# A change to a kernel

A Trainium2 kernel in raw Bass. Each change is traced through the code before it is run; then its result is given, and at the end why.

## The inputs

From the reference program:

~~~python
kernel_name = 'mk_gnn_resnorm_d2_gnn_r64_11d99d'
~~~

The reference program's inputs, by name, type and shape:

~~~text
x: float32 [50000, 256]
src: int32 [25000]
dst: int32 [25000]
edge_weight: float32 [25000]
node_vec: float32 [50000]
L0_gnn_W_mean: float32 [256, 256]
L0_gnn_b_mean: float32 [256]
L0_gnn_W_ego: float32 [256, 128]
L0_gnn_b_ego: float32 [128]
L0_gnn_W_nb: float32 [256, 128]
L0_gnn_b_nb: float32 [128]
L0_gnn_gate_weight: float32 []
L0_gnn_gate_bias: float32 []
L1_gnn_W1: float32 [4, 256, 256]
L1_gnn_b1: float32 [4, 256]
L1_gnn_W2: float32 [4, 256, 64]
L1_gnn_b2: float32 [4, 64]
L1_gnn_A1: float32 [4, 129, 129]
L1_gnn_ab1: float32 [4, 129]
L1_gnn_A2: float32 [4, 129, 1]
L1_gnn_ab2: float32 [4, 1]
~~~

## The kernel

This version passes the check below. Parts that the changes do not touch are left out, as marked.

~~~python
import numpy as np
import concourse.bass as bass
from concourse import mybir
from contextlib import ExitStack
F32, F32R, F16 = mybir.dt.float32, mybir.dt.float32r, mybir.dt.float16
BF16, I32 = mybir.dt.bfloat16, mybir.dt.int32
ALU, ACT = mybir.AluOpType, mybir.ActivationFunctionType
AX = mybir.AxisListType
P, D = 128, 256
HEADS, HID, FEAT = 4, 256, 64
ATT = 2 * FEAT + 1
EPS = 1e-5
HALF = 5
CHUNK = 4
class Steps:
    def __init__(self, eng, sem, base=0):
        self.eng, self.sem, self.base, self.n = eng, sem, base, 0
    def done(self, ins):
        ins.then_inc(self.sem, 1)
        self.n += 1
    def wait(self, back=0):
        self.eng.wait_ge(self.sem, self.base + (self.n - back))
# ... lines 23 to 34 left out
def skewed(eng, n, unroll, stages):
    def step(j, q):
        for fn, lag in stages:
            t = j * unroll + (q - lag)
            if not isinstance(t, int) or 0 <= t < n:
                fn(t, (q - lag) % unroll)
    rounds, left = n // unroll, n % unroll
    for j in range(min(2, rounds)):
        for q in range(unroll):
            step(j, q)
    if rounds > 2:
        with eng.Fori(2, rounds) as j:
            for q in range(unroll):
                step(j, q)
    for q in range(left + max(lag for _, lag in stages)):
        step(rounds, q)
def straight(n, unroll, stages):
    for k in range(n + max(lag for _, lag in stages)):
        for fn, lag in stages:
            if 0 <= k - lag < n:
                fn(k - lag, (k - lag) % unroll)
def after(t, k):
    return not isinstance(t, int) or t >= k
def row1(ap):
    return ap.unsqueeze(0)
def build(nc, x, src, dst, edge_weight, node_vec, W_mean, b_mean, W_ego, b_ego, W_nb, b_nb, gate_weight,
          gate_bias, W1, b1, W2, b2, A1, ab1, A2, ab2, out):
    N, E = x.shape[0], src.shape[0]
    NT = N // P
# ... lines 64 to 66 left out
    ET = EC + 1
# ... lines 68 to 70 left out
    with ExitStack() as ctx:
        def sb(n, s, d=F32):
            return ctx.enter_context(nc.sbuf_tensor(n, s, d))
        def sem(n):
            return ctx.enter_context(nc.semaphore(n))
        part = [ExitStack()]
        def tmp(n, s, d=F32):
            return part[0].enter_context(nc.sbuf_tensor(n, s, d))
# ... lines 79 to 81 left out
        bank = [ctx.enter_context(nc.psum_tensor(f"bank{i}", [P, 512], F32)) for i in range(8)]
        U = D + P
# ... lines 84 to 90 left out
        DIG = 256
        ident = sb("ident", [P, P])
        iota_d = sb("iota_d", [P, DIG], F16)
        iota_p = sb("iota_p", [P, 1])
        below = sb("below", [P, P])
        zero_row = sb("zero_row", [P, U])
        NB = 512
        AB = HEADS * ATT
        bias_all = sb("bias_all", [P, NB])
# ... lines 100 to 105 left out
        eps_c = sb("eps_c", [P, 1])
        b1c = sb("b1c", [P, 2 * HEADS])
# ... lines 108 to 113 left out
        ab2b = sb("ab2b", [P, HEADS])
# ... lines 115 to 120 left out
        head_end = sb("head_end", [P, ET])
        pad_neg = sb("pad_neg", [P, ET])
        head_n = sb("head_n", [P, 4])
# ... lines 124 to 133 stand in the diff
        row_r, row_nb = sb("row_r", [P, NT + 1]), sb("row_nb", [P, NT + 1])
        dig = sb("dig", [P, 2, ET])
        earlier16 = sb("earlier16", [P, P], F16)
        rest16 = sb("rest16", [P, P], F16)
        ones16 = sb("ones16", [P, P], F16)
        one_row = sb("one_row", [P, DIG])
        BASE = 1 << 15
        assert P * ET < BASE
        ident16 = sb("ident16", [P, P], F16)
# ... lines 143 to 153 left out
        CLEARS = 19
# ... lines 155 to 162 left out
        planes_ready, nibbles_counted, spread_ready, counted = (sem(n) for n in (
            "planes_ready nibbles_counted spread_ready counted").split())
        dve1 = sem("dve1")
# ... lines 166 to 172 stand in the diff
            def _(sp):
                n = [0]
                def load(dst_, src_):
                    sp.dma_start(dst_, src_).then_inc(in_sem, 16)
# ... lines 177 to 339 left out
        XB = 3
        X = [tmp(f"X{s}", [P, HALF, D]) for s in range(XB)]
        H = [tmp(f"H{s}", [P, HALF, U]) for s in range(2)]
        XR = 4
# ... lines 344 to 396 left out
        AC = 8
        acc = [tmp(f"acc{q}", [P, D]) for q in range(AC)]
        cn = [tmp(f"cn{q}", [P, U]) for q in range(RS)]
        AR = 4
# ... lines 401 to 416 left out
        NODE, PRODS = (1, 2, 3), (5, 6, 7)
# ... lines 418 to 427 left out
        with nc.Block() as block:
# ... lines 429 to 867 left out
            def _(pe):
                t_ = nc.tensor
                def turn(p):
                    if p:
                        pe.wait_ge(xt_copied, p)
                    for t in range(2 * p, min(2 * p + 2, NT + 1)):
                        h, k = t // HALF, t % HALF
                        if k == 0:
                            pe.wait_ge(x_in[h % XB], (h // XB + 1) * 16)
                        for c in range(2):
                            o = t % 2 * D + c * P
                            ins = t_.transpose(bank[0][:, o:o + P], X[h % XB][:, k, c * P:(c + 1) * P], ident[:, :])
                    ins.then_inc(xt_ready, 1)
# ... lines 881 to 955 left out
                def product_carry():
                    pe.wait_ge(turned_out, PAIRS + 1)
                    for c in range(2):
                        ins = t_.matmul(bank[6][:, 0:384], accT[0][:, 0, c * P:(c + 1) * P], w_nb[:, c, :],
# ... lines 960 to 981 left out
                for b in NODE:
                    ins = t_.matmul(bank[b][:, 0:384], ident[:, :], w_node[:, 0, :], start=True, stop=True)
# ... lines 984 to 989 left out
        US = ET // 2
# ... lines 991 to 993 left out
        u_x = [tmp(f"u_x{s}", [P, 4, D]) for s in range(2)]
        u_st = tmp("u_st", [P, 4, 6])
        u_mv = [tmp(f"u_mv{s}", [P, 4, 2]) for s in range(2)]
# ... lines 997 to 1004 stand in the diff
        w_most, w_least = tmp("w_most", [P, MB]), tmp("w_least", [P, MB])
        w_pow, w_up = tmp("w_pow", [P, MB], I32), tmp("w_up", [P, MB], I32)
        w_down = tmp("w_down", [P, MB])
        w_turned, up_ready, up_rows, rows_read, w1_scaled = (sem(n) for n in (
            "w1_turned w1_up_ready w1_up_rows w1_rows_read w1_scaled").split())
        hidT = [tmp(f"hidT{m}", [P, 512]) for m in range(8)]
# ... lines 1011 to 1016 left out
        h_in = [sem(f"h_in{s}") for s in range(2)]
        last_in, last_done = sem("last_in"), sem("last_done")
        OU, OLEFT = NT // OS, NT % OS
        assert OU == US - 1 and 0 < OLEFT < OS
        att = tmp("att", [P, AB])
        ajunk = tmp("ajunk", [P, AB])
        d_slot = tmp("d_slot", [P, 2, HEADS])
        u_full = sem("u_full")
# ... lines 1025 to 1037 stand in the diff
            def _(pool):
                g = nc.gpsimd
                def fetch(u, s):
                    if after(u, 2):
# ... lines 1042 to 1066 left out
                skewed(pool, US, 2, [(gate, 1), (fetch, 0)])
            @block.sync
            def _(sp):
                def keep_x(u, s):
# ... lines 1071 to 1076 stand in the diff
                                 feat[s][:, :, :]).then_inc(f_out[s], 16)
                def load_h(u, s):
                    if after(u, 2):
                        sp.wait_ge(o_done, u * OS - OS)
                    if isinstance(u, int) and u == OU:
                        sp.dma_start(h_row[s][:, 0:OLEFT, :], h_main[:, OU * OS:NT, 1, 0:D]).then_inc(h_in[s], 16)
                    else:
                        sp.dma_start(h_row[s][:, :, :], h_main[:, bass.ds(u * OS, OS), 1, 0:D]).then_inc(h_in[s], 16)
                def keep_o(u, s):
                    if isinstance(u, int) and u == OU:
                        sp.wait_ge(o_done, NT)
                        sp.dma_start(o_main[:, OU * OS:NT, :], o_row[s][:, 0:OLEFT, :]).then_inc(o_out[s], 16)
                    else:
# ... lines 1090 to 1096 stand in the diff
                    sp.wait_ge(o_out[s], US // 2 * 16)
                sp.wait_ge(last_done, 1)
                sp.dma_start(out[N - P:N], o_last[:, :]).then_inc(o_out[0], 16)
                sp.wait_ge(o_out[0], US // 2 * 16 + 16)
            @block.scalar
            def _(act):
                a = nc.scalar
                def root(u, s):
                    act.wait_ge(v_mv, u * 4 + 4)
                    a.activation(u_sd[:, :], u_mv[s][:, :, 1], ACT.Sqrt, bias=eps_c[:, 0:1]).then_inc(v_sd, 1)
# ... lines 1107 to 1130 stand in the diff
                    if after(u, 2):
                        act.wait_ge(a_ready, u * 2 - 2)
                        act.wait_ge(f_ready, u * 2 - 2)
                    for h in range(2):
                        a.activation(catT[s][:, k, h, :, :], bank[4 + k][:, h * 2 * P:(h + 1) * 2 * P]
                                     .rearrange("p (b e) -> p b e", b=2), ACT.Identity,
                                     bias=b2c[:, 2 * k + h:2 * k + h + 1]).then_inc(cat_ready, 1)
                def seed(u, b):
# ... lines 1139 to 1147 left out
                def seed_1(u, s):
# ... lines 1149 to 1151 left out
                def relu_2(u, s):
                    relu(u, 2)
                def relu_4(u, s):
                    relu(u, 4)
                def relu_6(u, s):
# ... lines 1157 to 1159 left out
                def features_1(u, s):
                    features(u, s, 1)
                def norm_o(u, s, k):
# ... lines 1163 to 1167 left out
                    if not left or k < OLEFT:
                        t = u * OS + k
                        a.activation(o_row[s][:, k, :], h_row[s][:, k, :], ACT.Identity, bias=row_nb[:, bass.ds(t, 1)],
                                     scale=row_r[:, bass.ds(t, 1)]).then_inc(o_done, 1)
# ... lines 1172 to 1175 left out
                def norm_o_2(u, s):
                    norm_o(u, s, 2)
                def norm_o_3(u, s):
                    norm_o(u, s, 3)
                act.wait_ge(last_in, 16)
# ... lines 1181 to 1189 stand in the diff
                def stat(u, s):
                    dve.wait_ge(u_gated, u + 1)
                    if after(u, 2):
                        dve.wait_ge(v_x, u * 4 - 4)
                    dve.sem_inc(dve_hop, 1)
# ... lines 1195 to 1203 left out
                def scale(u, s):
                    dve.wait_ge(v_sd, u + 1)
                    if after(u, 1):
                        dve.wait_ge(v_x, u * 4)
                    v.reciprocal(u_r[:, :], u_sd[:, :]).then_inc(v_r, 1)
                    dve.wait_ge(v_r, u + 1)
                    v.scalar_tensor_tensor(out=u_nb[:, :], in0=u_mv[s][:, :, 0], scalar=-1.0, in1=u_r[:, :],
# ... lines 1211 to 1224 stand in the diff
                        dve.wait_ge(f_out[s], (u - s) * 8)
                    at = FEAT + 32 * part
                    for e in range(4):
                        ins = v.transpose(feat[s][e * 32:(e + 1) * 32, :, :]
                                          .rearrange("p b (h f) -> p h b f", h=HEADS)[:, :, :, at - FEAT:at - FEAT + 32],
                                          catT[s][at:at + 32, :, :, :, e * 32:(e + 1) * 32]
                                          .rearrange("p k h b e -> p (k h) b e"))
                    ins.then_inc(f_ready, 1)
                def dots(u, s, b):
# ... lines 1234 to 1242 left out
                    for h in range(HEADS):
                        sl = slice(h * ATT, (h + 1) * ATT)
                        v.scalar_tensor_tensor(out=ajunk[:, sl], in0=att[:, sl], scalar=0.0, in1=a2b[:, sl],
                                               op0=ALU.max, op1=ALU.mult, accum_out=d_slot[:, b, h:h + 1])\
# ... lines 1247 to 1255 stand in the diff
                    relu(u, 3)
                def relu_5(u, s):
# ... lines 1258 to 1301 stand in the diff
                    dots(u, s, 1)
                st = Steps(dve, dve1, dve_at[0])
                def scale_w1():
# ... lines 1305 to 1329 left out
                    for i in range(2):
                        sl = slice(i * 512, (i + 1) * 512)
                        for c in range(2):
                            v.tensor_tensor(w1f[:, c, sl], w1f[:, c, sl], bank[i][:, :], ALU.mult)\
                                .then_inc(rows_read, 1)
                    dve.wait_ge(rows_read, 4)
                    st.done(v.tensor_copy(w1h[:, :, :], w1f[:, :, :]))
                    st.wait()
                    st.done(v.tensor_tensor(w1l[:, :, :], w1f[:, :, :], w1h[:, :, :], ALU.subtract))
# ... lines 1339 to 1373 stand in the diff
                def features(u, k):
                    if k == 0:
                        pe.wait_ge(act_hid, u * 4 + 4)
                        pe.wait_ge(dve_hid, u * 4 + 4)
                        if after(u, 1):
                            pe.wait_ge(cat_ready, u * 4)
                    for h in range(2):
                        for c in range(2):
                            m = 2 * (2 * k + h) + c
                            for side in range(2):
                                ins = t_.matmul(bank[4 + k][side * FEAT:(side + 1) * FEAT, h * 2 * P:(h + 1) * 2 * P],
# ... lines 1385 to 1387 left out
                def scores(u, s, b):
                    pe.wait_ge(cat_ready, u * 4 + 4)
                    pe.wait_ge(s_seeded, u * 4 + 2 * b + 2)
                    for k in range(2):
                        for h in range(2):
                            ins = t_.matmul(bank[6 + k][:, h * ATT:(h + 1) * ATT], catT[s][:, k, h, b, :],
# ... lines 1394 to 1406 left out
                def hidden_3_4(u, s):
                    hidden(u, s, 3)
                    hidden(u, s, 4)
                def hidden_5(u, s):
                    hidden(u, s, 5)
                def scores_1(u, s):
                    scores(u, s, 1)
                def hidden_6(u, s):
                    hidden(u, s, 6)
                def hidden_7(u, s):
                    hidden(u, s, 7)
                for k in range(2):
                    ins = t_.matmul(bank[6 + k][:, 0:AB // 2], ident[:, :], ab1b[:, 0:AB // 2], start=True, stop=True)
                ins.then_inc(opened_s, 1)
                for m in range(MB):
                    for c in range(2):
                        o = (2 * m + c) % 4 * P
                        ins = t_.transpose(bank[2 + m // 2][:, o:o + P], w1f[:, c, m * P:(m + 1) * P], ident[:, :])
                ins.then_inc(w_turned, 1)
                pe.wait_ge(up_ready, 1)
                for m in range(MB):
                    o = m % 4 * P
                    ins = t_.transpose(bank[m // 4][:, o:o + P],
# ... lines 1430 to 1493 stand in the diff
                def load(u, s):
                    if u >= RING:
                        sp.wait_ge(z_seeded, u - (RING - 1))
                        sp.wait_ge(val_ready, u - (RING - 1))
                    sp.dma_start(er[s][:, :, :], edge_tab[bass.ds(u * 2, 2)].rearrange("b p d -> p b d"))\
                        .then_inc(er_in[s], 16)
                straight(ET // 2, RING, [(load, 0)])
            @block.gpsimd
# ... lines 1502 to 1507 stand in the diff
                def put(t, q):
                    s = t // 2 % RING
                    pool.wait_ge(zo_ready, t + 1)
                    pool.sem_inc(pool_hop, 1)
                    g.indirect_dma_start(out=out, out_offset=bass.IndirectOffsetOnAxis(idx_s[:, t, 3:4], 0),
                                         in_=zo[s][:, q, :], in_offset=None, bounds_check=last,
# ... lines 1514 to 1516 left out
                g.indirect_dma_start(out=out, out_offset=bass.IndirectOffsetOnAxis(fix_i[:, 1:2], 0),
                                     in_=fix_o[:, :], in_offset=None, bounds_check=last, oob_is_err=False)\
                    .then_inc(fo_out, 16)
                for s in range(RING):
                    pool.wait_ge(zo_out[s], SLOTS[s] * 32 + IN0[s])
                pool.wait_ge(fo_out, 16)
# ... lines 1523 to 1533 stand in the diff
                        act.wait_ge(z_opened, 1)
                    a.activation(bank[Z0 + s][:, :].rearrange("p (b d) -> p b d", b=2), er[s][:, :, 0:D], ACT.Copy)\
                        .then_inc(z_seeded, 1)
                def choose(u, s):
                    if after(u, 2):
                        act.wait_ge(head_used, u * 2 - 2)
                    for k in range(2):
# ... lines 1541 to 1549 stand in the diff
                        act.wait_ge(zo_out[s], u // RING * 32 + IN0[s])
                    for k in range(2):
# ... lines 1552 to 1558 stand in the diff
                a.activation(fix_o[:, :], fix_z[:, :], ACT.Identity, bias=fix_s[:, 3:4], scale=fix_s[:, 2:3])\
                    .then_inc(fo_ready, 1)
            @block.vector
            def _(dve):
                v = nc.vector
                st = Steps(dve, dve1, dve_at[0])
# ... lines 1565 to 1612 stand in the diff
                    v.tensor_tensor(val[s][:, :, :].rearrange("p b (h f) -> p b h f", h=HEADS),
                                    er[s][:, :, D:2 * D].rearrange("p b (h f) -> p b h f", h=HEADS),
                                    wgt[:, bass.ds(u * 2, 2), :].unsqueeze(3).to_broadcast([P, 2, HEADS, FEAT]),
                                    ALU.mult).then_inc(val_ready, 1)
                def add(u, s):
                    dve.wait_ge(val_ready, u + 1)
# ... lines 1619 to 1627 left out
                def stat(u, s):
                    dve.wait_ge(z_ready, u + 1)
                    for k in range(2):
                        v.bn_stats(z_st[:, 2 * s + k, :], bank[Z0 + s][:, k * D:(k + 1) * D]).then_inc(zst, 1)
                def aggr(u, s):
                    dve.wait_ge(zst, u * 2 + 2)
# ... lines 1634 to 1639 stand in the diff
                        dve.wait_ge(zo_ready, 2 * (u - RING) + 2)
                    v.reciprocal(z_r[:, 2 * s:2 * s + 2], z_d[:, 2 * s:2 * s + 2]).then_inc(zr, 1)
                def shift(u, s):
                    dve.wait_ge(zr, u + 1)
                    v.scalar_tensor_tensor(out=z_b[:, 2 * s:2 * s + 2], in0=z_mv[:, 2 * s:2 * s + 2, 0], scalar=-1.0,
                                           in1=z_r[:, 2 * s:2 * s + 2], op0=ALU.mult, op1=ALU.mult).then_inc(znb, 1)
                def finish(u, s):
                    if u == ET // 2 - 1:
                        dve.wait_ge(agg_ready, ET)
                        v.tensor_tensor(tail[:, :].rearrange("p (h f) -> p h f", h=HEADS),
# ... lines 1650 to 1658 stand in the diff
                                        bank[0][:, 0:D].rearrange("p (h f) -> p h f", h=HEADS),
                                        fix_w[:, 2, :].unsqueeze(2).to_broadcast([P, HEADS, FEAT]), ALU.mult))
                st.wait()
                st.done(v.tensor_scalar(fix_w[:, 0, :], fix_w[:, 0, :], 1e-10, None, ALU.add))
# ... lines 1663 to 1678 left out
                st.done(v.reciprocal(fix_s[:, 2:3], fix_s[:, 1:2]))
                st.wait()
                v.scalar_tensor_tensor(out=fix_s[:, 3:4], in0=fix_mv[:, 0:1], scalar=-1.0, in1=fix_s[:, 2:3],
                                       op0=ALU.mult, op1=ALU.mult).then_inc(fnb, 1)
            @block.tensor
# ... lines 1684 to 1691 stand in the diff
                    pe.wait_ge(agg_ready, u * 2 + 2)
                    t_.matmul(bank[Z0 + s][:, :], ident[:, :], agg[s][:, :, :].rearrange("p b d -> p (b d)"),
                              start=False, stop=True, skip_group_check=True).then_inc(z_ready, 1)
                def heads(u, s):
                    for k in range(2):
                        pe.wait_ge(pick_ready, u * 2 + (k + 1))
# ... lines 1698 to 1729 left out
~~~

## The check

Each version is built for the chip and then run in the instruction-level simulator with its race detector on. The run must end, and the outputs must be finite and agree with the reference within bounds. A version can fail by a data race, a semaphore race, a deadlock, NaN or inf, wrong values, a read of memory that it has not written, or a refusal by the build. The simulator fills memory that was never written with NaN and refuses most reads of bytes that still belong to an earlier tile.

## Change 1, to the kernel above

~~~diff
--- before.py
+++ after.py
@@ -124,10 +124,6 @@
         fix_i = sb("fix_i", [P, 4], I32)
         earlier_same = sb("earlier_same", [P, P])
         score = sb("score", [P, ET, HEADS])
-        mx = sb("mx", [P, 2, HEADS])
-        mx_row = sb("mx_row", [P, 1])
-        mx_less = sb("mx_less", [P, HEADS])
-        table_try = sb("table_try", [P, 1])
         wgt = sb("wgt", [P, ET, HEADS])
         nv = sb("nv", [P, NT + 1])
         gates = sb("gates", [P, NT + 1, 3])
@@ -166,7 +162,7 @@
         dve_at = [0]
         act1 = sem("act1")
         act_hop = sem("act_hop")
-        pool_hop, dve_hop = sem("pool_hop"), sem("dve_hop")
+        pool_hop, dve_hop, sp_hop = sem("pool_hop"), sem("dve_hop"), sem("sp_hop")
         pc = [0]
         with nc.Block() as block:
             @block.sync
@@ -997,8 +993,11 @@
         u_sd = tmp("u_sd", [P, 4])
         u_r = tmp("u_r", [P, 4])
         u_nb = tmp("u_nb", [P, 4])
-        xh = [tmp(f"xh{s}", [P, 2, 512], F16) for s in range(2)]
-        xl = [tmp(f"xl{s}", [P, 2, 512], F16) for s in range(2)]
+        eh = [tmp(f"eh{s}", [P, 4 * D], F16) for s in range(2)]
+        el = tmp("el", [P, 4 * D], F16)
+        xh = [tmp(f"xh{s}", [P, 8, P], F16) for s in range(2)]
+        xl = [tmp(f"xl{s}", [P, 8, P], F16) for s in range(2)]
+        HB = (2, 3, 0, 1)
         MB = 2 * HEADS
         X_UP = float(1 << 11)
         TOP = 13
@@ -1025,13 +1024,13 @@
         u_in = [sem(f"u_in{s}") for s in range(2)]
         u_scaled, u_gated, u_sum = sem("u_scaled"), sem("u_gated"), sem("u_sum")
         opened_s, s_seeded = sem("scores_opened"), sem("scores_seeded")
-        names = ("v_stat v_mv v_sd v_r v_nb v_x t_ready t_high t_low w1_ready act_hid dve_hid w2_ready "
+        names = ("v_stat v_mv v_sd v_r v_nb v_x t_high t_low w1_ready act_hid dve_hid w2_ready "
                  "cat_ready f_ready a_ready at_read dots_done sc_done").split()
-        (v_stat, v_mv, v_sd, v_r, v_nb, v_x, t_ready, t_high, t_low, w1_ready, act_hid, dve_hid, w2_ready,
+        (v_stat, v_mv, v_sd, v_r, v_nb, v_x, t_high, t_low, w1_ready, act_hid, dve_hid, w2_ready,
          cat_ready, f_ready, a_ready, at_read, dots_done, sc_done) = (sem(n) for n in names)
-        mx_ready, mx_turned, mx_found, mx_spread = (sem(n) for n in (
-            "mx_ready mx_turned mx_found mx_spread").split())
         x_out = [sem(f"x_out{s}") for s in range(2)]
+        h_turned = [sem(f"h_turned{s}") for s in range(2)]
+        l_turned = [sem(f"l_turned{s}") for s in range(2)]
         f_out = [sem(f"f_out{s}") for s in range(2)]
         with nc.Block() as block:
             @block.gpsimd
@@ -1071,6 +1070,18 @@
                     sp.wait_ge(v_x, u * 4 + 4)
                     sp.dma_start(edge_tab[bass.ds(u * 2, 2), :, 0:D].rearrange("b p d -> p b d"),
                                  u_x[s][:, 0:2, :]).then_inc(x_out[s], 16)
+                def turn_h(u, s):
+                    sp.wait_ge(t_high, u + 1)
+                    if after(u, 2):
+                        sp.wait_ge(w1_ready, u * 8 - 8)
+                    sp.sem_inc(sp_hop, 1)
+                    sp.dma_start_transpose(xh[s][:, :, :], eh[s][:, :]).then_inc(h_turned[s], 16)
+                def turn_l(u, s):
+                    sp.wait_ge(t_low, u + 1)
+                    if after(u, 2):
+                        sp.wait_ge(w1_ready, u * 8 - 8)
+                    sp.sem_inc(sp_hop, 1)
+                    sp.dma_start_transpose(xl[s][:, :, :], el[:, :]).then_inc(l_turned[s], 16)
                 def keep_f(u, s):
                     sp.wait_ge(f_ready, u * 2 + 2)
                     sp.dma_start(edge_tab[bass.ds(u * 2, 2), :, D:2 * D].rearrange("b p d -> p b d"),
@@ -1090,7 +1101,7 @@
                         sp.wait_ge(o_done, u * OS + OS)
                         sp.dma_start(o_main[:, bass.ds(u * OS, OS), :], o_row[s][:, :, :]).then_inc(o_out[s], 16)
                 sp.dma_start(h_last[:, :], hc_tab[N - P:N, 1, 0:D]).then_inc(last_in, 16)
-                skewed(sp, US, 2, [(keep_f, 4), (keep_o, 4), (keep_x, 0), (load_h, 2)])
+                skewed(sp, US, 2, [(keep_o, 4), (turn_l, 1), (keep_f, 4), (keep_x, 0), (turn_h, 0), (load_h, 2)])
                 for s in range(2):
                     sp.wait_ge(x_out[s], US // 2 * 16)
                     sp.wait_ge(f_out[s], US // 2 * 16)
@@ -1107,24 +1118,24 @@
                 def norm(u, s):
                     act.wait_ge(v_nb, u + 1)
                     if after(u, 2):
-                        act.wait_ge(t_ready, u - 1)
+                        act.wait_ge(t_low, u - 1)
                         act.wait_ge(x_out[s], (u - s) * 8)
                     for k in range(4):
                         a.activation(u_x[s][:, k, :], u_h[s][:, k, :], ACT.Identity, bias=u_nb[:, k:k + 1],
                                      scale=u_r[:, k:k + 1]).then_inc(v_x, 1)
                 def high(u, s):
-                    act.wait_ge(t_ready, u + 1)
+                    act.wait_ge(v_x, u * 4 + 4)
                     if after(u, 2):
-                        act.wait_ge(w1_ready, u * 8 - 8)
-                    for c in range(2):
-                        a.activation(xh[s][:, c, :], bank[c][:, :], ACT.Copy, scale=X_UP).then_inc(t_high, 1)
+                        act.wait_ge(h_turned[s], (u - s) * 8)
+                    a.activation(eh[s][:, :], u_x[s][:, :, :].rearrange("p k d -> p (k d)"), ACT.Copy, scale=X_UP)\
+                        .then_inc(t_high, 1)
                 def relu(u, m):
                     act.wait_ge(w1_ready, u * 8 + (m + 1))
                     if m == 0 and isinstance(u, int) and u == 0:
                         act.wait_ge(w1_scaled, 1)
                     if m == 0 and after(u, 1):
                         act.wait_ge(w2_ready, u * 2)
-                    a.activation(hidT[m][:, :], bank[2 + m % 2][:, :], ACT.Relu, bias=b1c[:, m:m + 1])\
+                    a.activation(hidT[m][:, :], bank[HB[m % 4]][:, :], ACT.Relu, bias=b1c[:, m:m + 1])\
                         .then_inc(act_hid, 1)
                 def features(u, s, k):
                     act.wait_ge(w2_ready, u * 2 + (k + 1))
@@ -1181,9 +1192,8 @@
                 a.activation(o_last[:, :], h_last[:, :], ACT.Identity, bias=row_nb[:, NT:NT + 1],
                              scale=row_r[:, NT:NT + 1]).then_inc(last_done, 1)
                 skewed(act, US, 2, [(norm_o_0, 3), (norm_o_1, 3), (seed_0, 3), (features_0, 3), (relu_0, 2),
-                                    (features_1, 3), (root, 0), (relu_2, 2), (norm, 0), (relu_4, 2), (norm_o_2, 3),
-                                    (seed_1, 3), (high, 1), (norm_o_3, 3), (relu_6, 2)])
-                a.activation(table_try[:, :], zero_row[:, 0:1], ACT.Exp)
+                                    (features_1, 3), (root, 0), (relu_2, 2), (norm, 0), (relu_4, 2), (high, 0),
+                                    (norm_o_2, 3), (seed_1, 3), (norm_o_3, 3), (relu_6, 2)])
             @block.vector
             def _(dve):
                 v = nc.vector
@@ -1211,14 +1221,15 @@
                                            op0=ALU.mult, op1=ALU.mult).then_inc(v_nb, 1)
                 def relu(u, m):
                     dve.wait_ge(w1_ready, u * 8 + (m + 1))
-                    v.tensor_scalar(hidT[m][:, :], bank[2 + m % 2][:, :], b1c[:, m:m + 1], 0.0, ALU.add, ALU.max)\
+                    v.tensor_scalar(hidT[m][:, :], bank[HB[m % 4]][:, :], b1c[:, m:m + 1], 0.0, ALU.add, ALU.max)\
                         .then_inc(dve_hid, 1)
                 def low(u, s):
-                    for c in range(2):
-                        dve.wait_ge(t_high, u * 2 + (c + 1))
-                        v.scalar_tensor_tensor(out=xl[s][:, c, :], in0=bank[c][:, :], scalar=X_UP,
-                                               in1=xh[s][:, c, :], op0=ALU.mult, op1=ALU.subtract)\
-                            .then_inc(t_low, 1)
+                    dve.wait_ge(t_high, u + 1)
+                    if after(u, 1):
+                        dve.wait_ge(l_turned[1 - s], (u + s) * 8)
+                    v.scalar_tensor_tensor(out=el[:, :], in0=u_x[s][:, :, :].rearrange("p k d -> p (k d)"),
+                                           scalar=X_UP, in1=eh[s][:, :], op0=ALU.mult, op1=ALU.subtract)\
+                        .then_inc(t_low, 1)
                 def turn_feat(u, s, part):
                     dve.wait_ge(cat_ready, u * 4 + 4)
                     if after(u, 2) and part == 0:
@@ -1247,9 +1258,7 @@
                             .then_inc(dots_done, 1)
                     if b:
                         dve.wait_ge(dots_done, u * 8 + 8)
-                        v.tensor_tensor(score[:, bass.ds(u * 2, 2), :], d_slot[:, :, :],
-                                        ab2b[:, :].unsqueeze(1).to_broadcast([P, 2, HEADS]), ALU.add)\
-                            .then_inc(sc_done, 1)
+                        v.tensor_copy(score[:, bass.ds(u * 2, 2), :], d_slot[:, :, :]).then_inc(sc_done, 1)
                 def relu_1(u, s):
                     relu(u, 1)
                 def relu_3(u, s):
@@ -1258,44 +1267,10 @@
                     relu(u, 5)
                 def relu_7(u, s):
                     relu(u, 7)
-                def last(u):
-                    return isinstance(u, int) and u == US - 1
                 def feat_0(u, s):
                     turn_feat(u, s, 0)
                 def feat_1(u, s):
-                    if not last(u):
-                        turn_feat(u, s, 1)
-                def last_feat(u, s):
-                    if last(u):
-                        turn_feat(u, s, 1)
-                MANY = ET - 8
-                def leak(lo, hi):
-                    dve.wait_ge(sc_done, hi // 2)
-                    st.done(v.scalar_tensor_tensor(out=score[:, lo:hi, :], in0=score[:, lo:hi, :], scalar=0.2,
-                                                   in1=score[:, lo:hi, :], op0=ALU.mult, op1=ALU.max))
-                def mask(lo, hi):
-                    st.wait()
-                    st.done(v.tensor_tensor(score[:, lo:hi, :], score[:, lo:hi, :], pad_neg[:, lo:hi].unsqueeze(2)
-                                            .to_broadcast([P, hi - lo, HEADS]), ALU.add))
-                def most(lo, hi, k):
-                    st.wait()
-                    st.done(v.tensor_reduce(mx[:, k, :], score[:, lo:hi, :].rearrange("p t h -> p h t"), AX.X,
-                                            ALU.max))
-                def most_so_far(u, s):
-                    if isinstance(u, int) and u >= US - 3:
-                        {US - 3: lambda: leak(0, MANY), US - 2: lambda: mask(0, MANY),
-                         US - 1: lambda: most(0, MANY, 0)}[u]()
-                def most_of_all():
-                    leak(MANY, ET)
-                    mask(MANY, ET)
-                    most(MANY, ET, 1)
-                    st.wait()
-                    v.tensor_tensor(mx[:, 0, :], mx[:, 0, :], mx[:, 1, :], ALU.max).then_inc(mx_ready, 1)
-                    dve.wait_ge(mx_turned, 1)
-                    v.tensor_reduce(mx_row[0:HEADS, :], bank[0][0:HEADS, 0:P], AX.X, ALU.max).then_inc(mx_found, 1)
-                    dve.wait_ge(mx_spread, 1)
-                    st.done(v.tensor_scalar(mx_less[:, :], bank[1][:, 0:HEADS], -1.0, None, ALU.mult))
-                    st.wait()
+                    turn_feat(u, s, 1)
                 def dots_0(u, s):
                     dots(u, s, 0)
                 def dots_1(u, s):
@@ -1339,35 +1314,26 @@
                     st.wait()
                     dve.sem_inc(w1_scaled, 1)
                 scale_w1()
-                skewed(dve, US, 2, [(stat, 0), (feat_1, 4), (relu_1, 2), (scale, 0), (most_so_far, 3), (feat_0, 3),
-                                    (relu_3, 2), (dots_0, 3), (last_feat, 3), (relu_5, 2), (low, 1), (dots_1, 3), (relu_7, 2)])
-                most_of_all()
+                skewed(dve, US, 2, [(stat, 0), (low, 1), (feat_1, 4), (relu_1, 2), (scale, 0), (feat_0, 3), (relu_3, 2),
+                                    (dots_0, 3), (relu_5, 2), (dots_1, 3), (relu_7, 2)])
                 dve_at[0] = st.base + st.n
             @block.tensor
             def _(pe):
                 t_ = nc.tensor
-                def turn(u, s):
-                    pe.wait_ge(v_x, u * 4 + 4)
-                    if after(u, 1):
-                        pe.wait_ge(t_low, u * 2)
-                    else:
-                        pe.wait_ge(rows_read, 4)
-                    for c in range(2):
-                        for k in range(4):
-                            ins = t_.transpose(bank[c][:, k * P:(k + 1) * P], u_x[s][:, k, c * P:(c + 1) * P],
-                                               ident[:, :])
-                    ins.then_inc(t_ready, 1)
                 def hidden(u, s, m):
                     if m == 0:
-                        pe.wait_ge(t_low, u * 2 + 2)
+                        pe.wait_ge(h_turned[s], (u - s) * 8 + 16)
                         if isinstance(u, int) and u == 0:
                             pe.wait_ge(w1_scaled, 1)
-                    if m > 1 or after(u, 1):
-                        pe.wait_ge(act_hid if m % 2 == 0 else dve_hid, u * 4 + m // 2)
+                    if m > 3 or after(u, 1):
+                        pe.wait_ge(act_hid if m % 2 == 0 else dve_hid, u * 4 + (m // 2 - 1))
                     n = 0
                     for w, xx in ((w1h, xh), (w1l, xh), (w1h, xl)):
+                        if m == 0 and xx is xl:
+                            pe.wait_ge(l_turned[s], (u - s) * 8 + 16)
                         for c in range(2):
-                            ins = t_.matmul(bank[2 + m % 2][:, :], w[:, c, m * P:(m + 1) * P], xx[s][:, c, :],
+                            ins = t_.matmul(bank[HB[m % 4]][:, :], w[:, c, m * P:(m + 1) * P],
+                                            xx[s][:, :, :].rearrange("p (k c) e -> p c k e", c=2)[:, c, :, :],
                                             start=n == 0, stop=n == 5)
                             n += 1
                     ins.then_inc(w1_ready, 1)
@@ -1430,64 +1396,45 @@
                                        w_up[:, m:m + 1].bitcast(F32).to_broadcast([P, P]), ident[:, :])
                 ins.then_inc(up_rows, 1)
                 skewed(pe, US, 2, [(hidden_0, 1), (features_0_1, 2), (hidden_1, 1), (hidden_2, 1), (scores_0, 2),
-                                   (hidden_3_4, 1), (turn, 0), (hidden_5, 1), (scores_1, 2), (hidden_6, 1),
-                                   (hidden_7, 1)])
-                pe.wait_ge(mx_ready, 1)
-                t_.transpose(bank[0][0:HEADS, 0:P], mx[:, 0, :], ident[:, :]).then_inc(mx_turned, 1)
-                pe.wait_ge(mx_found, 1)
-                t_.transpose(bank[1][:, 0:HEADS], mx_row[0:HEADS, 0:1].to_broadcast([HEADS, P]),
-                             ident[0:HEADS, 0:HEADS]).then_inc(mx_spread, 1)
+                                   (hidden_3_4, 1), (hidden_5, 1), (scores_1, 2), (hidden_6, 1), (hidden_7, 1)])
         give_back()
         RING = 6
         SLOTS = [len(range(s, ET // 2, RING)) for s in range(RING)]
         LASTS = (ET // 2 - 1) % RING
         Z0 = 2
+        raw = tmp("raw", [P, ET, HEADS])
         w_sum = tmp("w_sum", [P, ET, HEADS])
         back = tmp("back", [P, ET, HEADS])
         goes_back = tmp("goes_back", [P, ET])
         stops_back = tmp("stops_back", [P, ET])
         tail = tmp("tail", [P, D])
         w_end = tmp("w_end", [P, HEADS, ET])
-        WEIGHTS = (0, 12, 24, 40, 64, 96, 140, ET)
+        mx = tmp("mx", [P, HEADS])
+        mxa = tmp("mxa", [P, HEADS])
         er = [tmp(f"er{s}", [P, 2, 2 * D]) for s in range(RING)]
         val = [tmp(f"val{s}", [P, 2, D]) for s in range(RING)]
         agg = [tmp(f"agg{s}", [P, 2, D]) for s in range(RING)]
         zo = [tmp(f"zo{s}", [P, 2, D]) for s in range(RING)]
         pick = [tmp(f"pick{b}", [P, P]) for b in range(4)]
         z_st, z_mv = tmp("z_st", [P, 2 * RING, 6]), tmp("z_mv", [P, 2 * RING, 2])
-        z_d, z_r, z_b = (tmp(n, [P, 2 * RING]) for n in ("z_d", "z_r", "z_b"))
+        z_v, z_d, z_r, z_b = (tmp(n, [P, 2 * RING]) for n in ("z_v", "z_d", "z_r", "z_b"))
         fix_e, fix_z, fix_o = tmp("fix_e", [P, 2 * D]), tmp("fix_z", [P, D]), tmp("fix_o", [P, D])
         fix_st, fix_mv, fix_s = tmp("fix_st", [P, 6]), tmp("fix_mv", [P, 2]), tmp("fix_s", [P, 4])
         fix_w = tmp("fix_w", [P, 3, HEADS])
         fix_row = tmp("fix_row", [P, 1])
         fix_at = tmp("fix_at", [P, 1], I32)
-        (w_ready, den_ready, val_ready, agg_ready, pick_ready, head_used,
-         tail_ready, z_ready, zst, zmv, zsd, zr, znb, zo_ready, fix_x_in, at_ready, sums_ready,
+        (mx_ready, mxa_ready, sub_done, w_ready, den_ready, val_ready, agg_ready, pick_ready, head_used,
+         tail_ready, z_ready, zst, zmv, zvar, zsd, zr, znb, zo_ready, fix_x_in, at_ready, sums_ready,
          fvar, fsd, fnb, fo_ready, fo_out) = (sem(n) for n in (
-             "w_ready w_den_ready val_ready agg_ready pick_ready head_used "
-             "tail_ready z_ready z_stat z_aggr z_sd z_r z_nb zo_ready fix_x_in fix_at_ready sums_ready "
+             "mx_ready mxa_ready sub_done w_ready w_den_ready val_ready agg_ready pick_ready head_used "
+             "tail_ready z_ready z_stat z_aggr z_var z_sd z_r z_nb zo_ready fix_x_in fix_at_ready sums_ready "
              "fix_var fix_sd fix_nb fix_o_ready fix_o_out").split())
-        er_in = [sem(f"er_in{s}") for s in range(RING)]
+        er_in = x_out + f_out + h_in
+        ER0 = US // 2 * 16
         z_opened, z_seeded = sem("z_opened"), sem("z_seeded")
         zo_out = cn_out[0:RING]
         IN0 = [(len(range(2 * q, ET, RS)) + len(range(2 * q + 1, ET, RS))) * 16 for q in range(RING)]
         pair_rows = edge_tab.rearrange("b p d -> (b p) d")
-        def ahead(t):
-            return -1 if t < RING else 0
-        def stat_lag(t):
-            return 1 if t < 8 else 2
-        def scale_lag(t):
-            return 2 if t < 8 else 3
-        def norm_lag(t):
-            return 2 if t < 8 else 3 if t < 40 else 4
-        def at_once(t):
-            return 0
-        def staged(n, ring, stages):
-            for k in range(-1, n + 5):
-                for fn, lag in stages:
-                    for t in range(max(0, k - 5), min(n, k + 2)):
-                        if t + lag(t) == k:
-                            fn(t, t % ring)
         with nc.Block() as block:
             @block.sync
             def _(sp):
@@ -1502,6 +1449,8 @@
             def _(pool):
                 g = nc.gpsimd
                 last = pool.to_reg(N - 1)
+                pool.wait_ge(mx_ready, 1)
+                g.partition_all_reduce(mxa[:, :], mx[:, :], P, bass.bass_isa.ReduceOp.max).then_inc(mxa_ready, 1)
                 pool.wait_ge(at_ready, 1)
                 g.indirect_dma_start(out=fix_e[:, :], out_offset=None, in_=pair_rows,
                                      in_offset=bass.IndirectOffsetOnAxis(fix_at[:, :], 0)).then_inc(fix_x_in, 16)
@@ -1523,11 +1472,10 @@
             @block.scalar
             def _(act):
                 a = nc.scalar
-                for h in range(HEADS):
-                    a.activation(wgt[:, :, h], score[:, :, h], ACT.Exp, bias=mx_less[:, h:h + 1]).then_inc(w_ready, 1)
-                a.activation(table_try[:, :], zero_row[:, 0:1], ACT.Sqrt)
+                act.wait_ge(sub_done, 1)
+                a.activation(wgt[:, :, :], raw[:, :, :], ACT.Exp).then_inc(w_ready, 1)
                 def seed(u, s):
-                    act.wait_ge(er_in[s], u // RING * 16 + 16)
+                    act.wait_ge(er_in[s], u // RING * 16 + (16 + ER0))
                     if u >= RING:
                         act.wait_ge(zo_ready, 2 * (u - RING) + 2)
                     elif u == 0:
@@ -1541,9 +1489,8 @@
                         a.activation(pick[u % 2 * 2 + k][:, :], ident[:, :], ACT.Copy,
                                      scale=head_end[:, bass.ds(u * 2 + k, 1)]).then_inc(pick_ready, 1)
                 def root(u, s):
-                    act.wait_ge(zmv, 2 * u + 2)
-                    a.activation(z_d[:, 2 * s:2 * s + 2], z_mv[:, 2 * s:2 * s + 2, 1], ACT.Sqrt, bias=eps_c[:, 0:1])\
-                        .then_inc(zsd, 1)
+                    act.wait_ge(zvar, u + 1)
+                    a.activation(z_d[:, 2 * s:2 * s + 2], z_v[:, 2 * s:2 * s + 2], ACT.Sqrt).then_inc(zsd, 1)
                 def norm(u, s):
                     act.wait_ge(znb, u + 1)
                     if u >= RING:
@@ -1552,7 +1499,7 @@
                         q = 2 * s + k
                         a.activation(zo[s][:, k, :], bank[Z0 + s][:, k * D:(k + 1) * D], ACT.Identity,
                                      bias=z_b[:, q:q + 1], scale=z_r[:, q:q + 1]).then_inc(zo_ready, 1)
-                staged(ET // 2, RING, [(root, stat_lag), (seed, ahead), (choose, ahead), (norm, norm_lag)])
+                straight(ET // 2, RING, [(root, 3), (seed, 0), (choose, 0), (norm, 5)])
                 act.wait_ge(fvar, 1)
                 a.activation(fix_s[:, 1:2], fix_s[:, 0:1], ACT.Sqrt).then_inc(fsd, 1)
                 act.wait_ge(fnb, 1)
@@ -1565,48 +1512,49 @@
                 st.done(v.memset(goes_back[:, 0:1], 0.0))
                 st.done(v.tensor_copy(goes_back[:, 1:ET], same[:, ET - 1:0:-1]))
                 st.done(v.tensor_scalar(fix_row[:, :], head_n[:, 0:1], 1.0, 1.0, ALU.max, ALU.subtract))
+                for h in range(HEADS):
+                    st.done(v.tensor_scalar(score[:, :, h], score[:, :, h], ab2b[:, h:h + 1], None, ALU.add))
                 st.wait()
                 st.done(v.scalar_tensor_tensor(out=fix_at[:, :], in0=fix_row[:, :], scalar=float(P),
                                                in1=iota_p[:, :], op0=ALU.mult, op1=ALU.add))
+                st.done(v.scalar_tensor_tensor(out=raw[:, :, :], in0=score[:, :, :], scalar=0.2,
+                                               in1=score[:, :, :], op0=ALU.mult, op1=ALU.max))
                 st.done(v.tensor_scalar(stops_back[:, :], goes_back[:, :], -1.0, 1.0, ALU.mult, ALU.add))
                 st.wait()
                 dve.sem_inc(at_ready, 1)
+                st.done(v.tensor_tensor(raw[:, :, :], raw[:, :, :],
+                                        pad_neg[:, :].unsqueeze(2).to_broadcast([P, ET, HEADS]), ALU.add))
+                st.wait()
+                v.tensor_reduce(mx[:, :], raw[:, :, :].rearrange("p t h -> p h t"), AX.X, ALU.max)\
+                    .then_inc(mx_ready, 1)
+                dve.wait_ge(mxa_ready, 1)
                 for h in range(HEADS):
-                    dve.wait_ge(w_ready, h + 1)
+                    ins = v.tensor_scalar(raw[:, :, h], raw[:, :, h], mxa[:, h:h + 1], 0.0, ALU.subtract, ALU.min)
+                ins.then_inc(sub_done, 1)
+                dve.wait_ge(w_ready, 1)
+                for h in range(HEADS):
                     st.done(v.tensor_tensor_scan(w_sum[:, :, h], same[:, :], wgt[:, :, h], 0.0, ALU.mult, ALU.add))
                 st.wait()
                 st.done(v.tensor_tensor(back[:, :, :], w_sum[:, ::-1, :],
                                         stops_back[:, :].unsqueeze(2).to_broadcast([P, ET, HEADS]), ALU.mult))
-                st.done(v.memset(agg[RING - 1][:, 1, :], 0.0))
+                st.done(v.tensor_tensor(w_end[:, :, :], w_sum[:, :, :].rearrange("p t h -> p h t"),
+                                        head_end[:, :].unsqueeze(1).to_broadcast([P, HEADS, ET]), ALU.mult))
                 st.wait()
                 for h in range(HEADS):
                     st.done(v.tensor_tensor_scan(back[:, :, h], goes_back[:, :], back[:, :, h], 0.0, ALU.mult, ALU.add))
-                st.wait()
-                def divide(u, s):
-                    for lo, hi in zip(WEIGHTS, WEIGHTS[1:]):
-                        if 2 * u == max(lo - 2, 0):
-                            run = back[:, ET - hi:ET - lo, :]
-                            st.done(v.tensor_scalar(run, run, 1e-10, None, ALU.add))
-                            st.wait()
-                            st.done(v.reciprocal(run, run))
-                            st.wait()
-                            v.tensor_tensor(wgt[:, lo:hi, :], wgt[:, lo:hi, :], run[:, ::-1, :], ALU.mult)\
-                                .then_inc(den_ready, 1)
-                def head_totals(u, s):
-                    if u == 50:
-                        st.done(v.tensor_tensor(w_end[:, :, :], w_sum[:, :, :].rearrange("p t h -> p h t"),
-                                                head_end[:, :].unsqueeze(1).to_broadcast([P, HEADS, ET]), ALU.mult))
-                    if u == 56:
-                        st.wait()
-                        st.done(v.tensor_reduce(fix_w[:, 0, :], w_end[:, :, :], AX.X, ALU.add))
-                    if u == 62:
-                        st.wait()
-                        st.done(v.tensor_scalar(fix_w[:, 1, :], w_sum[:, ET - 1, :], 1e-10, None, ALU.add))
-                        st.done(v.tensor_scalar(fix_w[:, 2, :], fix_w[:, 0, :], 1e-10, None, ALU.add))
-                        st.wait()
+                st.done(v.tensor_reduce(fix_w[:, 0, :], w_end[:, :, :], AX.X, ALU.add))
+                st.done(v.memset(agg[RING - 1][:, 1, :], 0.0))
+                st.wait()
+                st.done(v.tensor_scalar(back[:, :, :], back[:, :, :], 1e-10, None, ALU.add))
+                st.done(v.tensor_scalar(fix_w[:, 1, :], w_sum[:, ET - 1, :], 1e-10, None, ALU.add))
+                st.done(v.tensor_scalar(fix_w[:, 2, :], fix_w[:, 0, :], 1e-10, None, ALU.add))
+                st.wait()
+                st.done(v.reciprocal(back[:, :, :], back[:, :, :]))
+                st.wait()
+                v.tensor_tensor(wgt[:, :, :], wgt[:, :, :], back[:, ::-1, :], ALU.mult).then_inc(den_ready, 1)
+                dve.wait_ge(den_ready, 1)
                 def weigh(u, s):
-                    dve.wait_ge(den_ready, len([lo for lo in WEIGHTS[:-1] if lo <= 2 * u]))
-                    dve.wait_ge(er_in[s], u // RING * 16 + 16)
+                    dve.wait_ge(er_in[s], u // RING * 16 + (16 + ER0))
                     if u >= RING:
                         dve.wait_ge(agg_ready, 2 * (u - RING) + 2)
                     dve.sem_inc(dve_hop, 1)
@@ -1634,6 +1582,10 @@
                     dve.sem_inc(dve_hop, 1)
                     for k in range(2):
                         v.bn_aggr(z_mv[:, 2 * s + k, :], z_st[:, 2 * s + k, :]).then_inc(zmv, 1)
+                def variance(u, s):
+                    dve.wait_ge(zmv, u * 2 + 2)
+                    v.tensor_scalar(z_v[:, 2 * s:2 * s + 2], z_mv[:, 2 * s:2 * s + 2, 1], EPS, None, ALU.add)\
+                        .then_inc(zvar, 1)
                 def scale(u, s):
                     dve.wait_ge(zsd, u + 1)
                     if u >= RING:
@@ -1650,9 +1602,8 @@
                                         agg[LASTS][:, 1, :].rearrange("p (h f) -> p h f", h=HEADS),
                                         fix_w[:, 1, :].unsqueeze(2).to_broadcast([P, HEADS, FEAT]), ALU.mult)\
                             .then_inc(tail_ready, 1)
-                staged(ET // 2, RING, [(divide, at_once), (stat, stat_lag), (weigh, at_once), (aggr, stat_lag),
-                                       (scale, scale_lag), (add, at_once), (finish, at_once), (shift, scale_lag),
-                                       (head_totals, at_once)])
+                straight(ET // 2, RING, [(stat, 3), (weigh, 0), (aggr, 3), (scale, 4), (add, 0), (finish, 0), (variance, 3),
+                                         (shift, 4)])
                 dve.wait_ge(sums_ready, 1)
                 st.done(v.tensor_tensor(fix_w[:, 0, :], bank[1][:, D:D + HEADS], fix_w[:, 0, :], ALU.add))
                 st.done(v.tensor_tensor(fix_z[:, :].rearrange("p (h f) -> p h f", h=HEADS),
@@ -1684,8 +1635,7 @@
             def _(pe):
                 t_ = nc.tensor
                 for s in range(RING):
-                    ins = t_.matmul(bank[Z0 + s][:, :], ident16[:, :],
-                                    iota_d[:, :].unsqueeze(1).to_broadcast([P, 2, DIG]), start=True, stop=True)
+                    ins = t_.matmul(bank[Z0 + s][:, :], ident[:, :], bias_all[:, :], start=True, stop=True)
                 ins.then_inc(z_opened, 1)
                 def join(u, s):
                     pe.wait_ge(z_seeded, u + 1)
~~~

### Trace

1. Hunks, in order.
 - `mx`, `mx_row`, `mx_less`, `table_try` leave the persistent buffers; `sp_hop` is added.
 - `eh` (2 slots) and `el` (1 slot) appear, F16 [P, 1024]. `xh`, `xl` become [P, 8, P]. `HB = (2, 3, 0, 1)`.
 - `t_ready` and the four `mx_*` semaphores go; `h_turned`, `l_turned` come.
 - SP gains `turn_h`, `turn_l`; ACT `norm`, `high`, `relu` and DVE `low`, `relu` change; PE `turn` goes; `hidden` uses banks 0–3.
 - The score bias, leaky step and maximum move to the last block, with `raw`, `mx`, `mxa` and `partition_all_reduce`.
 - `er_in = x_out + f_out + h_in` with base `ER0`; `staged` becomes `straight`; `z_v`/`variance` are added; bank opening uses `ident`, `bias_all`.

2. Is the transposed layout right? `eh[e, k*256 + c*128 + p]` forms block j = 2k+c, so `xh[p, j, e]` holds it. `"p (k c) e -> p c k e", c=2` picks chunk c and gives 4×128 = 512 moving columns, matching `bank[HB[m % 4]][:, :]`. The removed opening matmul also put a 3-D moving operand against a 512-column output, so the shape form is not new. The Trainium skill (DMA: Bandwidth & Descriptors) asks for HWDGE, 2-byte elements, an SBUF destination and partitions in multiples of 16: SP, F16, SBUF and 128 meet these.

3. Can transposes corrupt one another? The same page warns about two transposing streams. Both kinds are issued with `sp.dma_start_transpose`, one stream; no printed ACT or Pool line transposes by DMA. The bodies of `fetch` and `gate` are left out.

4. Reuse of `eh`. `high(u)` waits `h_turned[s] >= (u - s) * 8`: u=2 needs 16 (turn 0), u=3 needs 16 (turn 1), u=4 needs 32. The other reader is `low(u-2)`; `norm(u)`, earlier on ACT, waits `t_low >= u-1`, exactly `low(u-2)`. `u_x[s]` is protected by the same wait and the `x_out` wait.

5. Reuse of the single `el`. `low(u)` waits `l_turned[1 - s] >= (u + s) * 8`. At u=1, s=1 this is 16 on slot 0; at u=2 it is 16 on slot 1; at u=3 it is 32 on slot 0. Each is the completion of `turn_l(u-1)`.

6. Reuse of `xh`/`xl`. Both turns wait `w1_ready >= u*8-8`, the end of `hidden_7(u-2)`. PE waits for `h_turned[s] >= (u-s)*8+16` before m=0 and for `l_turned` before its third product. Completion counts cannot mix: turn u+2 of a slot starts only after `high` or the `low` chain has seen turn u's full 16.

7. PSUM banks. For m=0, `act_hid >= u*4-1` covers m=4 of u−1 in bank 2. For m=2, `u*4` covers m=6 in bank 0. For m=4, `u*4+1` covers m=0. The odd m give the same counts on `dve_hid`, banks 3 and 1. At u=0, m=0..3 skip these waits; banks 0–5 were used by the W1 scaling, but `pe.wait_ge(w1_scaled, 1)` follows `rows_read >= 4` and `st.wait()`. The removed `rows_read` wait in `turn` is therefore covered.

8. Does `relu_1` overwrite `hidT[1]` while `features(u-1)` still reads it? `hidden_1(u)` stands after `features_0_1(u-1)` in the PE list, and the TensorE page says matmuls complete in program order. `w1_ready` carries that order.

9. Deadlock in the unit pipeline. At trip k SP runs keep_o(k−4), turn_l(k−1), keep_f(k−4), keep_x(k), turn_h(k), load_h(k−2).
 - turn_l(k−1) needs low(k−1), second in DVE trip k, which needs high(k−1) in ACT trip k−1.
 - keep_f(k−4) needs feat_1(k−4), third in DVE trip k.
 - `hidden_0(k-1)` on PE trip k needs turn_h(k−1) and turn_l(k−1); keep_o(k−4), ahead of the latter, needs norm_o from ACT trip k−1.
 - That ACT trip needs relu_6(k−3), hence hidden_6 in PE trip k−2. The dependencies listed here go back in trips or earlier in the same one; no cycle among them. At k=0 and 1 the lagged functions are skipped; the drain trips call only valid units.
 - `feat_1` for the last unit now runs in the drain, where `keep_f` still waits for it.

10. Reused load semaphores. The unit loop puts US/2 increments of 16 on each of `x_out`, `f_out` and `h_in`, so `ER0 = US // 2 * 16` is right (`load_h` handles `OU = US - 1` as well). SP waits for the first two. `h_in` consumption by `norm_o` is in left-out lines, though `o_done` drives `load_h` and the final `keep_o` waits. Six semaphores match RING. `load(u)` waits `z_seeded` and `val_ready >= u-5`, so load u−6 has been consumed.

11. Softmax. The bias is added to `score`, `st.wait()`, leaky into `raw`, `st.wait()`, padding, `st.wait()`, reduce, `mx_ready`. Pool reduces across partitions, then DVE subtracts `mxa` and caps at 0. Only the last of four carries `sub_done`; VectorE is strict FIFO, and `turn_feat` signals in that form too. ACT waits, then one Exp fills `wgt`; `w_ready >= 1` opens the scans. Pool waits mx_ready before at_ready; DVE raises at_ready first, blocking only on `mxa_ready`: no cycle. Whether `bass.bass_isa.ReduceOp.max` and the call signature are accepted rests on the builder; the Trainium skill supports partition reductions on GPSIMD only in general.

12. Denominators. `back` scans follow a wait; the 1e-10 addition, reciprocal and multiply are each separated by `st.wait()`. `fix_w[:, 0]` is reduced before the wait that precedes `fix_w[:, 2]`. `dve.wait_ge(den_ready, 1)` precedes `weigh`, which no longer needs a per-range count. The `agg[RING - 1]` memset is waited on as well.

13. Last pipeline. At trip k DVE runs stat(k−3), weigh(k), aggr(k−3), scale(k−4), add(k), finish(k), variance(k−3), shift(k−4); ACT runs root(k−3), seed(k), choose(k), norm(k−5). root(k−3) needs this trip's variance, and scale(k−4) needs last trip's root. norm(k−5) needs shift from trip k−1. seed(k) needs norm(k−6), from ACT trip k−1. No cycle in the printed stages; the PE stage list is left out.
 For reuse, variance(u) overwrites `z_v` read by root(u−6); DVE has already passed scale(u−1), waiting `zsd >= u`. scale waits `zo_ready` before `z_r`, and shift after it protects `z_b`.

14. Opening banks with `ident` and `bias_all` [P, 512] gives 512 fp32 columns, one bank, and sets every written bit with `start=True`. `seed` replaces the data after `z_opened`. Who fills all of `bias_all` is left out; it is a persistent input buffer.

15. Space: the unit phase grows by 3×2048 = 6144 bytes, less the persistent buffers removed; the last phase gains mainly `raw`, ET×16 bytes with ET < 256. The totals cannot be formed. The new semaphore tuple has 26 names on both sides.

16. No printed line fails. The riskiest new access is the transpose into `xh`/`xl` with the single `el`, closed by `dve.wait_ge(l_turned[1 - s], (u + s) * 8)` and the `w1_ready` waits. What remains uncertain is builder acceptance of the transpose and the reduce, space, and the fill of `bias_all`. The forecast is a pass.

Verdict before the run: it passes the check (chance of passing: 75 in 100).

### Result

The version passed the check. It also gave the right result on a Trainium2 chip.

## Why change 1 passed

A near version failed with a semaphore race:

~~~text
SemaphoreRace: SP (I-19005) increments semaphore 206:h_turned from 16 to 32 and is not ordered after PE (I-20161)'s wait for it >= 16, which can be met by SP (I-18997) (incremented it to 16) and also by this update: on hardware the wait may pass after either.
~~~

From that version to this one (the hunks that bear on the fault; 6 others are left out):

~~~diff
--- before.py
+++ after.py
@@ -1025,9 +1025,11 @@
         u_scaled, u_gated, u_sum = sem("u_scaled"), sem("u_gated"), sem("u_sum")
         opened_s, s_seeded = sem("scores_opened"), sem("scores_seeded")
-        names = ("v_stat v_mv v_sd v_r v_nb v_x t_high t_low h_turned l_turned w1_ready act_hid dve_hid w2_ready "
+        names = ("v_stat v_mv v_sd v_r v_nb v_x t_high t_low w1_ready act_hid dve_hid w2_ready "
                  "cat_ready f_ready a_ready at_read dots_done sc_done").split()
-        (v_stat, v_mv, v_sd, v_r, v_nb, v_x, t_high, t_low, h_turned, l_turned, w1_ready, act_hid, dve_hid, w2_ready,
+        (v_stat, v_mv, v_sd, v_r, v_nb, v_x, t_high, t_low, w1_ready, act_hid, dve_hid, w2_ready,
          cat_ready, f_ready, a_ready, at_read, dots_done, sc_done) = (sem(n) for n in names)
         x_out = [sem(f"x_out{s}") for s in range(2)]
+        h_turned = [sem(f"h_turned{s}") for s in range(2)]
+        l_turned = [sem(f"l_turned{s}") for s in range(2)]
         f_out = [sem(f"f_out{s}") for s in range(2)]
         with nc.Block() as block:
@@ -1074,5 +1076,5 @@
                         sp.wait_ge(w1_ready, u * 8 - 8)
                     sp.sem_inc(sp_hop, 1)
-                    sp.dma_start_transpose(xh[s][:, :, :], eh[s][:, :]).then_inc(h_turned, 16)
+                    sp.dma_start_transpose(xh[s][:, :, :], eh[s][:, :]).then_inc(h_turned[s], 16)
                 def turn_l(u, s):
                     sp.wait_ge(t_low, u + 1)
@@ -1125,5 +1127,5 @@
                     act.wait_ge(v_x, u * 4 + 4)
                     if after(u, 2):
-                        act.wait_ge(h_turned, u * 16 - 16)
+                        act.wait_ge(h_turned[s], (u - s) * 8)
                     a.activation(eh[s][:, :], u_x[s][:, :, :].rearrange("p k d -> p (k d)"), ACT.Copy, scale=X_UP)\
                         .then_inc(t_high, 1)
@@ -1321,5 +1323,5 @@
                 def hidden(u, s, m):
                     if m == 0:
-                        pe.wait_ge(h_turned, u * 16 + 16)
+                        pe.wait_ge(h_turned[s], (u - s) * 8 + 16)
                         if isinstance(u, int) and u == 0:
                             pe.wait_ge(w1_scaled, 1)
~~~

Unit 1's transposes may be in flight before PE has passed its wait for unit 0: `turn_h(1)` waits only for `t_high` (`w1_ready` enters from unit 2), and `high(1)` waits for no earlier transpose.

In the near version both units added 16 to one `h_turned`, which PE's `pe.wait_ge(h_turned, u * 16 + 16)` read at 16 for unit 0. The message shows this: SP's increment from 16 to 32 is not ordered after PE's wait for 16. The counts fix these as units 1 and 0: each unit adds 16, and PE waits for `u * 16 + 16`.

The rule comes from the message, and the Trainium skill (DMA: Bandwidth & Descriptors) gives the chip's reason: engines finish separately, so a shared semaphore can reach its count through a later DMA's early completions. It advises one semaphore per in-flight slot.

Here `.then_inc(h_turned[s], 16)` splits the counts. The next increment on slot 0 is `turn_h(2)`, behind `sp.wait_ge(w1_ready, u * 8 - 8)` at 8. `hidden_7(0)` supplies that eighth count, after PE's wait in program order. ACT is ordered too: `high(2)` waits for 16 on slot 0 before raising `t_high` to 3, which `turn_h(2)` needs.

The near version on a chip: not run.

The trace in hindsight. The forecast was right. Step 6 decided it: it found that a slot's next transpose follows PE's use of the previous one through `w1_ready`.

False in step 9: "At k=0 and 1 the lagged functions are skipped". At k=1 a lag of 1 gives unit 0, so `turn_l(0)`, `low(0)` and the `hidden` stages run; only lags of 2 or more are skipped.

Steps 3, 10, 13 and 14 touched left-out lines (Pool bodies, `norm_o`, the PE stage list, the fill of `bias_all`). Steps 11, 15 and 16 left acceptance of the transpose and `partition_all_reduce`, and space, to the builder. The pass settles these for this build and the checked inputs, and the chip run gave the right result.

To carry over. When a DMA is added whose successive issues can be in flight together and a wait takes only part of their increments, give each slot its own semaphore. Check that the next increment on a slot is ordered, for every wait on its previous count, after that wait or after the increments that the wait counted; here it is ordered after the waits, through `w1_ready` for PE and `t_high` for ACT.
